# Expert stage: deeper row and output buffering, with the output scaling moved one pipeline step later on the scalar engine

A Trainium2 kernel in raw Bass, reviewed for correctness before it was run.

## The reference

~~~python
import numpy as np
import jax
import jax.numpy as jnp
def _softmax(x, axis=-1):
    return jax.nn.softmax(x, axis=axis)
def _gelu(x):
    return jax.nn.gelu(x, approximate=True)
def _silu(x):
    return jax.nn.silu(x)
def _sigmoid(x):
    return jax.nn.sigmoid(x)
def _layernorm(x, axis=-1, eps=1e-05):
    m = jnp.mean(x, axis=axis, keepdims=True)
    v = jnp.var(x, axis=axis, keepdims=True)
    return (x - m) / jnp.sqrt(v + eps)
def _scatter_add(tgt, idx, src, axis=0):
    return tgt.at[idx].add(src)
def _segment_sum(src, seg, n):
    return jax.ops.segment_sum(src, seg, n)
kernel_name = 'mk_conv_attn_hybrid_d2_conv_nchw256_r2_8558f2'
def setup_inputs(seed: int=0):
    np.random.seed(seed)
    _w = jnp.asarray
    def _rec_inputs():
        import jax
        import jax.numpy as jnp
        _gk = jax.random.key(seed)
        x = 7.22e-05 + 1 * jax.random.normal(jax.random.fold_in(_gk, 1), (8, 128, 32, 32), jnp.float32)
        return x
    x = _rec_inputs()
    def _L0_conv_setup():
        import jax, jax.numpy as jnp
        import numpy as np
        C = 128
        G = 8
        K = 9
        DWK = 3
        OFFSET_SCALE = 1.0
        N, H, W = (8, 32, 32)
        key = jax.random.key(seed)
        ks = jax.random.split(key, 6)
        def init(k, shape, fan):
            return jax.random.normal(k, shape, jnp.float32) * fan ** (-0.5)
        return {'x': jax.random.normal(ks[0], (N, C, H, W), jnp.float32), 'dw_w': init(ks[1], (C, 1, DWK, DWK), DWK * DWK), 'dw_b': jnp.zeros((C,), jnp.float32), 'om_w': init(ks[2], (G * K * 3, C), C) * 0.01, 'om_b': jnp.zeros((G * K * 3,), jnp.float32), 'vp_w': init(ks[3], (C, C), C), 'vp_b': jnp.zeros((C,), jnp.float32), 'op_w': init(ks[4], (C, C), C)}
    _L0_conv_all = _L0_conv_setup()
    _L0_conv_in = {k: v for k, v in _L0_conv_all.items() if k in ('dw_w', 'dw_b', 'om_w', 'om_b', 'vp_w', 'vp_b', 'op_w')}
    del _L0_conv_all
    def _L1_attn_setup():
        import jax, jax.numpy as jnp
        import numpy as np
        E = 128
        H = 8
        DK = 32
        DV = E // H
        LB = 32
        LF = 32
        WIN = LB + LF + 1
        NEG = -1000000000.0
        def _layer_norm(x, g, b, eps=1e-05):
            m = jnp.mean(x, axis=-1, keepdims=True)
            v = jnp.var(x, axis=-1, keepdims=True)
            return (x - m) * jax.lax.rsqrt(v + eps) * g + b
        def _local_rel_attention(x, Wq, bq, Wk, bk, Wv, bv, Wo, bo, rel_bias):
            B, S, _ = x.shape
            q = (x @ Wq + bq).reshape(B, S, H, DK).transpose(0, 2, 1, 3)
            k = (x @ Wk + bk).reshape(B, S, H, DK).transpose(0, 2, 1, 3)
            v = (x @ Wv + bv).reshape(B, S, H, DV).transpose(0, 2, 1, 3)
            kp = jnp.pad(k, ((0, 0), (0, 0), (LB, LF), (0, 0)))
            vp = jnp.pad(v, ((0, 0), (0, 0), (LB, LF), (0, 0)))
            scale = 1.0 / np.sqrt(DK)
            scores = jnp.stack([jnp.einsum('bhsd,bhsd->bhs', q, kp[:, :, w:w + S]) for w in range(WIN)], axis=-1) * scale
            scores = scores + rel_bias[None, :, None, :]
            key_pos = jnp.arange(S)[:, None] + jnp.arange(WIN)[None, :] - LB
            valid = (key_pos >= 0) & (key_pos < S)
            scores = jnp.where(valid[None, None], scores, NEG)
            p = jax.nn.softmax(scores, axis=-1)
            out = sum((p[..., w, None] * vp[:, :, w:w + S, :] for w in range(WIN)))
            out = out.transpose(0, 2, 1, 3).reshape(B, S, H * DV)
            return out @ Wo + bo
        key = jax.random.key(seed)
        ks = jax.random.split(key, 8)
        B, S = (4, 4096)
        s_in = 1.0 / np.sqrt(E)
        inp = {'x': jax.random.normal(ks[0], (B, S, E), jnp.float32), 'Wq': jax.random.normal(ks[1], (E, H * DK), jnp.float32) * s_in, 'bq': jnp.zeros((H * DK,), jnp.float32), 'Wk': jax.random.normal(ks[2], (E, H * DK), jnp.float32) * s_in, 'bk': jnp.zeros((H * DK,), jnp.float32), 'Wv': jax.random.normal(ks[3], (E, H * DV), jnp.float32) * s_in, 'bv': jnp.zeros((H * DV,), jnp.float32), 'Wo': jax.random.normal(ks[4], (H * DV, E), jnp.float32) * s_in, 'bo': jnp.zeros((E,), jnp.float32), 'rel_bias': jax.random.normal(ks[5], (H, WIN), jnp.float32) * 0.02, 'ln1_g': jnp.ones((E,), jnp.float32), 'ln1_b': jnp.zeros((E,), jnp.float32), 'W_lin': jax.random.normal(ks[6], (E, E), jnp.float32) * s_in, 'b_lin': jnp.zeros((E,), jnp.float32), 'ln2_g': jnp.ones((E,), jnp.float32), 'ln2_b': jnp.zeros((E,), jnp.float32)}
        return inp
    _L1_attn_all = _L1_attn_setup()
    _L1_attn_in = {k: v for k, v in _L1_attn_all.items() if k in ('Wq', 'bq', 'Wk', 'bk', 'Wv', 'bv', 'Wo', 'bo', 'rel_bias', 'ln1_g', 'ln1_b', 'W_lin', 'b_lin', 'ln2_g', 'ln2_b')}
    del _L1_attn_all
    def _L1_ffn_setup():
        import jax, jax.numpy as jnp
        import numpy as np
        TOP_K = 2
        LN_EPS = 1e-05
        key = jax.random.key(seed)
        ks = jax.random.split(key, 8)
        B, S, D, E, H = (16, 512, 128, 8, 512)
        x = jax.random.normal(ks[0], (B, S, D), dtype=jnp.float32)
        Wr = jax.random.normal(ks[1], (D, E), dtype=jnp.float32) * 0.1
        br = jnp.zeros((E,), dtype=jnp.float32)
        ln_g = jnp.ones((E, D), dtype=jnp.float32)
        ln_b = jnp.zeros((E, D), dtype=jnp.float32)
        W1 = jax.random.normal(ks[2], (E, D, H), dtype=jnp.float32) * (1.0 / np.sqrt(D))
        b1 = jnp.zeros((E, H), dtype=jnp.float32)
        W2 = jax.random.normal(ks[3], (E, H, D), dtype=jnp.float32) * (1.0 / np.sqrt(H))
        b2 = jnp.zeros((E, D), dtype=jnp.float32)
        return {'x': x, 'Wr': Wr, 'br': br, 'ln_g': ln_g, 'ln_b': ln_b, 'W1': W1, 'b1': b1, 'W2': W2, 'b2': b2}
    _L1_ffn_all = _L1_ffn_setup()
    _L1_ffn_in = {k: v for k, v in _L1_ffn_all.items() if k in ('Wr', 'br', 'ln_g', 'ln_b', 'W1', 'b1', 'W2', 'b2')}
    del _L1_ffn_all
    return {'x': x, 'L0_conv_dw_w': _L0_conv_in['dw_w'], 'L0_conv_dw_b': _L0_conv_in['dw_b'], 'L0_conv_om_w': _L0_conv_in['om_w'], 'L0_conv_om_b': _L0_conv_in['om_b'], 'L0_conv_vp_w': _L0_conv_in['vp_w'], 'L0_conv_vp_b': _L0_conv_in['vp_b'], 'L0_conv_op_w': _L0_conv_in['op_w'], 'L1_attn_Wq': _L1_attn_in['Wq'], 'L1_attn_bq': _L1_attn_in['bq'], 'L1_attn_Wk': _L1_attn_in['Wk'], 'L1_attn_bk': _L1_attn_in['bk'], 'L1_attn_Wv': _L1_attn_in['Wv'], 'L1_attn_bv': _L1_attn_in['bv'], 'L1_attn_Wo': _L1_attn_in['Wo'], 'L1_attn_bo': _L1_attn_in['bo'], 'L1_attn_rel_bias': _L1_attn_in['rel_bias'], 'L1_attn_ln1_g': _L1_attn_in['ln1_g'], 'L1_attn_ln1_b': _L1_attn_in['ln1_b'], 'L1_attn_W_lin': _L1_attn_in['W_lin'], 'L1_attn_b_lin': _L1_attn_in['b_lin'], 'L1_attn_ln2_g': _L1_attn_in['ln2_g'], 'L1_attn_ln2_b': _L1_attn_in['ln2_b'], 'L1_ffn_Wr': _L1_ffn_in['Wr'], 'L1_ffn_br': _L1_ffn_in['br'], 'L1_ffn_ln_g': _L1_ffn_in['ln_g'], 'L1_ffn_ln_b': _L1_ffn_in['ln_b'], 'L1_ffn_W1': _L1_ffn_in['W1'], 'L1_ffn_b1': _L1_ffn_in['b1'], 'L1_ffn_W2': _L1_ffn_in['W2'], 'L1_ffn_b2': _L1_ffn_in['b2']}
def reference(x, L0_conv_dw_w, L0_conv_dw_b, L0_conv_om_w, L0_conv_om_b, L0_conv_vp_w, L0_conv_vp_b, L0_conv_op_w, L1_attn_Wq, L1_attn_bq, L1_attn_Wk, L1_attn_bk, L1_attn_Wv, L1_attn_bv, L1_attn_Wo, L1_attn_bo, L1_attn_rel_bias, L1_attn_ln1_g, L1_attn_ln1_b, L1_attn_W_lin, L1_attn_b_lin, L1_attn_ln2_g, L1_attn_ln2_b, L1_ffn_Wr, L1_ffn_br, L1_ffn_ln_g, L1_ffn_ln_b, L1_ffn_W1, L1_ffn_b1, L1_ffn_W2, L1_ffn_b2):
    import jax
    import jax.numpy as jnp
    def _L0_conv_ref(x, dw_w, dw_b, om_w, om_b, vp_w, vp_b, op_w):
        import jax, jax.numpy as jnp
        import numpy as np
        C = 128
        G = 8
        K = 9
        DWK = 3
        OFFSET_SCALE = 1.0
        N, H, W = (8, 32, 32)
        n, c, h, w = x.shape
        cg = c // G
        L = h * w
        xf = x.transpose(0, 2, 3, 1).reshape(n, L, c)
        value = (xf @ vp_w.T + vp_b).reshape(n, L, G, cg)
        om_in = jax.lax.conv_general_dilated(x, dw_w, (1, 1), 'SAME', feature_group_count=c, dimension_numbers=('NCHW', 'OIHW', 'NCHW')) + dw_b[None, :, None, None]
        om = om_in.transpose(0, 2, 3, 1).reshape(n, L, c) @ om_w.T + om_b
        om = om.reshape(n, h, w, G, K * 3)
        off = om[..., :2 * K].reshape(n, h, w, G, K, 2) * OFFSET_SCALE
        mask = om[..., 2 * K:]
        d = jnp.arange(-1, 2, dtype=jnp.float32)
        dy, dx = jnp.meshgrid(d, d, indexing='ij')
        base = jnp.stack([dy.ravel(), dx.ravel()], -1)
        py = jnp.arange(h, dtype=jnp.float32).reshape(1, h, 1, 1, 1) + base[:, 0].reshape(1, 1, 1, 1, K) + off[..., 0]
        px = jnp.arange(w, dtype=jnp.float32).reshape(1, 1, w, 1, 1) + base[:, 1].reshape(1, 1, 1, 1, K) + off[..., 1]
        y0 = jnp.floor(py)
        x0 = jnp.floor(px)
        ty = py - y0
        tx = px - x0
        y0i = y0.astype(jnp.int32)
        x0i = x0.astype(jnp.int32)
        def gather(yi, xi, wgt):
            valid = (yi >= 0) & (yi < h) & (xi >= 0) & (xi < w)
            idx = jnp.clip(yi, 0, h - 1) * w + jnp.clip(xi, 0, w - 1)
            idx = idx.transpose(0, 1, 2, 4, 3).reshape(n, L * K, G)[..., None]
            g = jnp.take_along_axis(value, idx, axis=1)
            g = g.reshape(n, h, w, K, G, cg).transpose(0, 1, 2, 4, 3, 5)
            return g * (wgt * valid)[..., None]
        sampled = gather(y0i, x0i, (1 - ty) * (1 - tx)) + gather(y0i, x0i + 1, (1 - ty) * tx) + gather(y0i + 1, x0i, ty * (1 - tx)) + gather(y0i + 1, x0i + 1, ty * tx)
        out = jnp.einsum('nhwgk,nhwgkc->nhwgc', mask, sampled)
        out = out.reshape(n, L, c) @ op_w.T
        return out.reshape(n, h, w, c).transpose(0, 3, 1, 2)
    def _L1_attn_ref(x, Wq, bq, Wk, bk, Wv, bv, Wo, bo, rel_bias, ln1_g, ln1_b, W_lin, b_lin, ln2_g, ln2_b):
        import jax, jax.numpy as jnp
        import numpy as np
        E = 128
        H = 8
        DK = 32
        DV = E // H
        LB = 32
        LF = 32
        WIN = LB + LF + 1
        NEG = -1000000000.0
        def _layer_norm(x, g, b, eps=1e-05):
            m = jnp.mean(x, axis=-1, keepdims=True)
            v = jnp.var(x, axis=-1, keepdims=True)
            return (x - m) * jax.lax.rsqrt(v + eps) * g + b
        def _local_rel_attention(x, Wq, bq, Wk, bk, Wv, bv, Wo, bo, rel_bias):
            B, S, _ = x.shape
            q = (x @ Wq + bq).reshape(B, S, H, DK).transpose(0, 2, 1, 3)
            k = (x @ Wk + bk).reshape(B, S, H, DK).transpose(0, 2, 1, 3)
            v = (x @ Wv + bv).reshape(B, S, H, DV).transpose(0, 2, 1, 3)
            kp = jnp.pad(k, ((0, 0), (0, 0), (LB, LF), (0, 0)))
            vp = jnp.pad(v, ((0, 0), (0, 0), (LB, LF), (0, 0)))
            scale = 1.0 / np.sqrt(DK)
            scores = jnp.stack([jnp.einsum('bhsd,bhsd->bhs', q, kp[:, :, w:w + S]) for w in range(WIN)], axis=-1) * scale
            scores = scores + rel_bias[None, :, None, :]
            key_pos = jnp.arange(S)[:, None] + jnp.arange(WIN)[None, :] - LB
            valid = (key_pos >= 0) & (key_pos < S)
            scores = jnp.where(valid[None, None], scores, NEG)
            p = jax.nn.softmax(scores, axis=-1)
            out = sum((p[..., w, None] * vp[:, :, w:w + S, :] for w in range(WIN)))
            out = out.transpose(0, 2, 1, 3).reshape(B, S, H * DV)
            return out @ Wo + bo
        res = _local_rel_attention(x, Wq, bq, Wk, bk, Wv, bv, Wo, bo, rel_bias)
        xs = _layer_norm(x + res, ln1_g, ln1_b)
        res = jax.nn.relu(xs @ W_lin + b_lin)
        xs = _layer_norm(xs + res, ln2_g, ln2_b)
        return xs
    def _L1_ffn_ref(x, Wr, br, ln_g, ln_b, W1, b1, W2, b2):
        import jax, jax.numpy as jnp
        import numpy as np
        TOP_K = 2
        LN_EPS = 1e-05
        B, S, D = x.shape
        N = B * S
        xt = x.reshape(N, D)
        logits = xt @ Wr + br
        probs = jax.nn.softmax(logits, axis=-1)
        top_p, top_idx = jax.lax.top_k(probs, TOP_K)
        weights = top_p / top_p.sum(axis=-1, keepdims=True)
        mu = xt.mean(axis=-1, keepdims=True)
        var = ((xt - mu) ** 2).mean(axis=-1, keepdims=True)
        xn = (xt - mu) * jax.lax.rsqrt(var + LN_EPS)
        xe = xn[None, :, :] * ln_g[:, None, :] + ln_b[:, None, :]
        h = jax.nn.gelu(jnp.einsum('end,edh->enh', xe, W1) + b1[:, None, :], approximate=False)
        y = jnp.einsum('enh,ehd->end', h, W2) + b2[:, None, :]
        y_tok = jnp.transpose(y, (1, 0, 2))
        sel = jnp.take_along_axis(y_tok, top_idx[:, :, None], axis=1)
        out = (weights[:, :, None] * sel).sum(axis=1)
        return out.reshape(B, S, D)
    def _gn(v, G=32, eps=1e-05):
        B_, C_, H_, W_ = v.shape
        g = v.reshape(B_, G, C_ // G, H_, W_)
        m = jnp.mean(g, axis=(2, 3, 4), keepdims=True)
        s = jnp.var(g, axis=(2, 3, 4), keepdims=True)
        return ((g - m) / jnp.sqrt(s + eps)).reshape(v.shape)
    def _ln_c(v, eps=1e-06):
        m = jnp.mean(v, axis=1, keepdims=True)
        s = jnp.var(v, axis=1, keepdims=True)
        return (v - m) / jnp.sqrt(s + eps)
    def _ln_t(v, eps=1e-05):
        m = jnp.mean(v, axis=-1, keepdims=True)
        s = jnp.var(v, axis=-1, keepdims=True)
        return (v - m) / jnp.sqrt(s + eps)
    def _to_tokens(v):
        B_, C_, H_, W_ = v.shape
        return v.reshape(B_, C_, H_ * W_).transpose(0, 2, 1)
    def _from_tokens(t, like):
        B_, C_, H_, W_ = like.shape
        return t.transpose(0, 2, 1).reshape(B_, C_, H_, W_)
    x = x + _L0_conv_ref(_gn(x), L0_conv_dw_w, L0_conv_dw_b, L0_conv_om_w, L0_conv_om_b, L0_conv_vp_w, L0_conv_vp_b, L0_conv_op_w)
    t = _to_tokens(x)
    t = t + _L1_attn_ref(_ln_t(t), L1_attn_Wq, L1_attn_bq, L1_attn_Wk, L1_attn_bk, L1_attn_Wv, L1_attn_bv, L1_attn_Wo, L1_attn_bo, L1_attn_rel_bias, L1_attn_ln1_g, L1_attn_ln1_b, L1_attn_W_lin, L1_attn_b_lin, L1_attn_ln2_g, L1_attn_ln2_b)
    t = t + _L1_ffn_ref(_ln_t(t), L1_ffn_Wr, L1_ffn_br, L1_ffn_ln_g, L1_ffn_ln_b, L1_ffn_W1, L1_ffn_b1, L1_ffn_W2, L1_ffn_b2)
    x = _from_tokens(t, x)
    return x
_drawn_inputs = setup_inputs
def setup_inputs(seed=0):
    import zlib
    import numpy as np
    out = dict(_drawn_inputs(seed))
    spreads = {'L0_conv_dw_b': (0.0, 0.761),
     'L0_conv_om_b': (0.0, 0.1),
     'L0_conv_vp_b': (0.0, 0.1),
     'L1_attn_bq': (0.0, 0.354),
     'L1_attn_bk': (0.0, 0.8),
     'L1_attn_bv': (0.0, 0.1),
     'L1_attn_bo': (0.0, 0.1),
     'L1_attn_ln1_g': (1.0, 0.2),
     'L1_attn_ln1_b': (0.0, 0.1),
     'L1_attn_b_lin': (0.0, 0.1),
     'L1_attn_ln2_g': (1.0, 0.2),
     'L1_attn_ln2_b': (0.0, 0.1),
     'L1_ffn_br': (0.0, 0.1),
     'L1_ffn_ln_g': (1.0, 0.2),
     'L1_ffn_ln_b': (0.0, 0.319),
     'L1_ffn_b1': (0.0, 0.311),
     'L1_ffn_b2': (0.0, 0.1)}
    factors = {'L1_attn_rel_bias': 7.079}
    for name, (base, spread) in spreads.items():
        noise = np.random.default_rng([zlib.crc32(name.encode()), seed]).standard_normal(out[name].shape)
        drawn = base * np.exp(spread * noise) if base else spread * noise
        out[name] = jnp.asarray(drawn.astype(out[name].dtype))
    for name, factor in factors.items():
        out[name] = (out[name] * factor).astype(out[name].dtype)
    return out
~~~

## The kernel before

This version passed the check below.

Parts that the change does not touch are left out, as marked.

~~~python
from contextlib import ExitStack
import concourse.bass as bass
from concourse import mybir
ALU = mybir.AluOpType
ACT = mybir.ActivationFunctionType
AX = mybir.AxisListType
F32 = mybir.dt.float32
I32 = mybir.dt.int32
BF16 = mybir.dt.bfloat16
U32 = mybir.dt.uint32
P = 128
IMAGES, SIDE = 8, 32
PIX = SIDE * SIDE
TOK = IMAGES * PIX
CH = 512
HALF = SIDE // 2
NCH = TOK // CH
TPC = CH // P
GROUPS, CG, K = 8, 16, 9
GK = GROUPS * K
WIN5 = 25
PAD3, PAD5 = SIDE + 2, SIDE + 4
HEADS, DK, DV = 8, 32, 16
REACH = 32
QB = 64
UNITS = PIX // (2 * QB)
EXPERTS, HID = 8, 512
HC = HID // P
NEG = -1e9
REGION = TOK + P
BLOCKS = 2 * TOK // P + EXPERTS
SPARE = EXPERTS
SLOTS = EXPERTS * REGION + SPARE * P
PADS = EXPERTS + SPARE
ROW = P + 4
EPS = 1e-5
# ... lines 37 to 42 left out
def sb(nc, st, name, shape, dt=F32):
    return st.enter_context(nc.sbuf_tensor(name, shape, dt))
def ps(nc, st, name, shape=(P, CH), dt=F32):
    return st.enter_context(nc.psum_tensor(name, list(shape), dt))
def sem(nc, st, name):
    return st.enter_context(nc.semaphore(name))
def front(nc, d, X, VP, OM, flag):
    with ExitStack() as st:
# ... lines 51 to 88 left out
        with nc.Block() as block:
# ... lines 90 to 104 left out
            def _(act):
# ... lines 106 to 110 left out
                def image(n, j, first):
# ... lines 112 to 114 left out
                    act.activation(xnp[j][:, 1:1 + SIDE, 1:1 + SIDE],
                                   X[:, bass.ds(n * PIX, PIX)].rearrange("p (a b) -> p a b", a=SIDE),
                                   ACT.Identity, bias=nb[:, bass.ds(n, 1)],
                                   scale=rs[:, bass.ds(n, 1)]).then_inc(normed, 1)
                    for h in range(2):
                        act.wait_ge(val_done, n * 2 + h + 1)
# ... lines 121 to 212 left out
def sample_fast(nc, d, X, VP, OM):
    ROWS = 3 * GROUPS * 5
    with ExitStack() as st:
# ... lines 216 to 220 left out
        A = sb(nc, st, "s_A", [P, TPC, GROUPS, WIN5])
        MY = sb(nc, st, "s_MY", [P, 3, TPC, GK])
        PR = sb(nc, st, "s_PR", [P, 3, 3, TPC, GK])
        rest = sb(nc, st, "s_rest", [P, TPC, 5, GROUPS * 5])
        parts = sb(nc, st, "s_parts", [P, TPC, 5, 3, GROUPS * 5], BF16)
        AT = [sb(nc, st, f"s_AT{j}", [ROWS, 5, CH], BF16) for j in range(2)]
# ... lines 227 to 229 left out
        NB = 4
# ... lines 231 to 252 left out
        NPE, NPO = (WIN5 + 1) // 2, WIN5 // 2
        STEPS = 5
        with nc.Block() as block:
# ... lines 256 to 282 left out
            def _(act):
                act.wait_ge(w_in, 48)
                act.wait_ge(zeroed, 1)
                act.activation(ident[:], identf[:], ACT.Copy).then_inc(cast, 1)
                act.activation(sel[:], self32[:], ACT.Copy).then_inc(cast, 1)
                def chunk(c, j, first):
                    act.wait_ge(coef, c * 9 + 9)
                    if not (isinstance(c, int) and c == 0):
                        act.wait_ge(turned, c * 3)
                    for t in range(TPC):
                        act.activation(parts[:, t, :, 0].rearrange("p q (g b) -> p q g b", b=5),
                                       A[:, t].rearrange("p g (q b) -> p q g b", b=5),
                                       ACT.Copy).then_inc(high, 1)
                    act.wait_ge(left, c * TPC + TPC)
                    act.activation(parts[:, :, :, 1], rest[:], ACT.Copy).then_inc(mid, 1)
                    act.activation(A[:].rearrange("p t g w -> p (t g w)"),
                                   zero[:].to_broadcast([P, TPC * GROUPS * WIN5]), ACT.Copy)\
# ... lines 300 to 302 left out
                    for q in range(0, 5, 2):
                        act.wait_ge(turned, c * 3 + q // 2 + 1)
                        w = min(2, 5 - q)
                        act.activation(AT[j][:, q:q + w], p_tr[(q // 2) % 2][0:ROWS, 0:w], ACT.Copy)\
                           .then_inc(stored, 1)
                chunk(0, 0, True)
                chunk(1, 1, True)
                with act.Fori(1, IMAGES) as n:
                    chunk(n * 2, 0, False)
                    chunk(n * 2 + 1, 1, False)
            @block.vector
            def _(dve):
                def weights(c, first):
# ... lines 316 to 318 left out
                    dve.scalar_tensor_tensor(MY[:, 2], oy, 0.0, m, ALU.max, ALU.mult)
                    dve.scalar_tensor_tensor(MY[:, 0], oy, 0.0, m, ALU.min, ALU.mult).then_inc(step, 1)
                    dve.wait_ge(step, b + 1)
                    dve.tensor_tensor(MY[:, 1], m, MY[:, 2], ALU.subtract).then_inc(step, 1)
                    dve.wait_ge(step, b + 2)
                    dve.tensor_tensor(MY[:, 1], MY[:, 1], MY[:, 0], ALU.add).then_inc(step, 1)
                    dve.wait_ge(step, b + 3)
                    for r in range(3):
                        dve.scalar_tensor_tensor(PR[:, r, 2], ox, 0.0, MY[:, r], ALU.max, ALU.mult)
                    for r in range(3):
                        ins = dve.scalar_tensor_tensor(PR[:, r, 0], ox, 0.0, MY[:, r], ALU.min, ALU.mult)
                    ins.then_inc(step, 1)
                    dve.wait_ge(step, b + 4)
                    flat = "p r t k -> p r (t k)"
                    dve.tensor_tensor(PR[:, :, 1].rearrange(flat), MY[:].rearrange(flat),
                                      PR[:, :, 2].rearrange(flat), ALU.subtract).then_inc(step, 1)
                    dve.wait_ge(step, b + 5)
                    dve.tensor_tensor(PR[:, :, 1].rearrange(flat), PR[:, :, 1].rearrange(flat),
                                      PR[:, :, 0].rearrange(flat), ALU.add)
# ... lines 338 to 360 left out
                def multiply(c, n, h, taps):
                    for t in taps:
                        dve.wait_ge(bc, c * WIN5 + t + 1)
                        m = t // 2
                        if t % 2 == 0:
                            out = prod_pe[m % 3]
                            if m >= 3 or m == 0:
                                dve.wait_ge(opm, c * NPE + max(m - 2, 0))
                        else:
                            out = prod_pool[m % 3]
                            if m >= 3 or m == 0:
                                dve.wait_ge(summed, c * (NPO - 1) + max(m - 3, min(m, 1)))
                        y, x = t // 5, t % 5
# ... lines 374 to 386 left out
                with dve.Fori(0, IMAGES - 1) as n:
                    for h in range(2):
                        c = n * 2 + h
                        multiply(c, n, h, range(0, 12))
                        weights(c + 1, False)
                        multiply(c, n, h, range(12, 15))
                        split_rest(c + 1)
# ... lines 394 to 398 left out
                multiply(c, n, 0, range(0, 12))
                weights(c + 1, False)
                multiply(c, n, 0, range(12, 15))
                split_rest(c + 1)
# ... lines 403 to 409 left out
            def _(pe):
                pe.wait_ge(cast, 2)
                LAG = 3
                def turn(c):
                    pe.wait_ge(low, c + 1)
                    for q in range(5):
                        if q == 4 :
                            pe.wait_ge(stored, c * 3 + 1)
                        if q == 0 and not (isinstance(c, int) and c == 0):
                            pe.wait_ge(stored, c * 3)
                        for t in range(TPC):
                            last = pe.transpose(p_tr[(q // 2) % 2][0:ROWS, q % 2, t * P:(t + 1) * P],
                                                parts[:, t, q].rearrange("p a b -> p (a b)"), ident[:])
                        if q % 2 or q == 4:
                            last.then_inc(turned, 1)
                def spread(c, j, t):
                    if t % 10 == 0:
                        pe.wait_ge(stored, c * 3 + t // 10 + 1)
                    if not (isinstance(c, int) and c * WIN5 + t < NB):
                        pe.wait_ge(mul, c * WIN5 + t - (NB - 1))
                    pe.matmul(p_bc[t % NB][:], sel[:, t % 5, :], AT[j][:, t // 5, :],
                              start=True, stop=True).then_inc(bc, 1)
                def project(c, j, m):
                    pe.wait_ge(mul, c * WIN5 + 2 * m + 1)
                    pe.matmul(p_out[j][:], opT[:], prod_pe[m % 3][:], start=(m == 0), stop=False)\
                      .then_inc(opm, 1)
                def chunk(c, j, first, last):
                    if not first:
                        pe.wait_ge(resid, c - 1)
                    for t in range(WIN5 + LAG):
                        if t < WIN5:
                            spread(c, j, t)
                        if t == WIN5 - 2 and not last:
                            turn(c + 1)
                        if t >= LAG and (t - LAG) % 2 == 0:
                            project(c, j, (t - LAG) // 2)
                    pe.wait_ge(summed, (c + 1) * (NPO - 1))
                    pe.matmul(p_out[j][:], opT[:], acc[j][:], start=False, stop=True).then_inc(outp, 1)
                turn(0)
                chunk(0, 0, True, False)
                chunk(1, 1, True, False)
                with pe.Fori(1, IMAGES - 1) as n:
                    chunk(n * 2, 0, False, False)
                    chunk(n * 2 + 1, 1, False, False)
                chunk(NCH - 2, 0, False, False)
                chunk(NCH - 1, 1, False, True)
def sample_general(nc, d, X, VP, OM, flag):
    TPI = PIX // P
    with ExitStack() as st:
# ... lines 459 to 464 left out
        W = [sb(nc, st, f"g_W{a}", [P, GK, SIDE]) for a in range(2)]
        outer = sb(nc, st, "g_outer", [P, SIDE, SIDE])
        AG = sb(nc, st, "g_AG", [P, PIX])
        AGT = sb(nc, st, "g_AGT", [P, TPI, P])
        VC = sb(nc, st, "g_VC", [P, PIX])
        VT = sb(nc, st, "g_VT", [P, TPI, P])
        S = sb(nc, st, "g_S", [P, P])
        ST = sb(nc, st, "g_ST", [P, P])
# ... lines 473 to 479 left out
        vout = sem(nc, st, "g_vout")
        step = sem(nc, st, "g_step")
        dist = sem(nc, st, "g_dist")
        tent = sem(nc, st, "g_tent")
# ... lines 484 to 493 left out
        with nc.Block() as block:
# ... lines 495 to 505 left out
            def _(dve):
                far = dve.value_load(flag[0:1, 0:1])
                with dve.If(far > 0):
                    dve.wait_ge(w_in, 16 * (IMAGES + 5))
                    with dve.Fori(0, IMAGES) as n:
# ... lines 511 to 514 left out
                        with dve.Fori(0, TPI) as t:
                            c = n * TPI + t
                            for a in range(2):
                                dve.scalar_tensor_tensor(
                                    pos[:, a], OM[:, bass.ds(c, 1), a * GK:(a + 1) * GK]
                                    .rearrange("p o k -> p (o k)"), pix[:, bass.ds(t, 1), a]
                                    , kern[:, a], ALU.add, ALU.add).then_inc(step, 1)
                            dve.wait_ge(step, c * 2 + 2)
                            for a in range(2):
                                dve.tensor_tensor(
# ... lines 525 to 558 left out
            def _(act):
                far = act.value_load(flag[0:1, 0:1])
                with act.If(far > 0):
                    with act.Fori(0, IMAGES) as n:
                        for h in range(2):
                            act.wait_ge(vturn, n + 1)
                            act.activation(VT[:, h * 4:h * 4 + 4].rearrange("p m c -> p (m c)"), p_tr[h][:],
                                           ACT.Copy).then_inc(vout, 1)
                        with act.Fori(0, TPI) as t:
                            c = n * TPI + t
                            for a in range(2):
                                act.wait_ge(dist, c * 2 + a + 1)
                                act.activation(W[a][:], W[a][:], ACT.Abs).then_inc(moved, 1)
                                act.wait_ge(moved, c * (2 + 2 * GROUPS) + a + 1)
                                act.activation(W[a][:], W[a][:], ACT.Relu, bias=1.0, scale=-1.0)\
                                   .then_inc(tent, 1)
                            with act.Fori(0, GROUPS) as g:
                                cg = c * GROUPS + g
                                act.wait_ge(applied, cg)
                                for h in range(2):
                                    act.wait_ge(turned, cg * 2 + h + 1)
                                    act.activation(AGT[:, h * 4:h * 4 + 4].rearrange("p m c -> p (m c)"),
                                                   p_tr[h][:], ACT.Copy).then_inc(moved, 1)
                act.nop()
            @block.tensor
# ... lines 584 to 618 left out
def token_norm(nc, d, X, XA):
    with ExitStack() as st:
# ... lines 621 to 634 left out
        with nc.Block() as block:
# ... lines 636 to 656 left out
            def _(act):
                act.preload_act_table_set("natural_log_exp_and_others")
                act.wait_ge(cleared, 3)
                with act.Fori(0, NCH // 4) as i:
# ... lines 661 to 666 left out
                    for k in range(4):
                        act.wait_ge(logged, i * 4 + k + 1)
                        act.activation(sq[k][:], sq[k][:], ACT.Exp, scale=-0.5).then_inc(inverted, 1)
            @block.vector
            def _(dve):
# ... lines 672 to 679 left out
def attention(nc, d, XA):
    PADA = PIX + 2 * REACH
    NBLK = PIX // QB
    VW = DV + 1
    with ExitStack() as st:
# ... lines 685 to 694 left out
        XS = [sb(nc, st, f"a_XS{j}", [P, PADA]) for j in range(2)]
        QT = [sb(nc, st, f"a_QT{j}", [P, 2, PIX]) for j in range(2)]
        KT = [sb(nc, st, f"a_KT{j}", [P, 2, PADA]) for j in range(2)]
        V = [sb(nc, st, f"a_V{j}", [P, NBLK, HEADS, VW]) for j in range(2)]
        E = [sb(nc, st, f"a_E{b}", [P, HEADS, P]) for b in range(2)]
        PT = [sb(nc, st, f"a_PT{b}", [P, HEADS, P]) for b in range(2)]
        nm = sb(nc, st, "a_nm", [P, 2, HEADS])
        rsum = sb(nc, st, "a_rsum", [P, 2, HEADS])
        O = [sb(nc, st, f"a_O{b}", [P, P]) for b in range(2)]
        OT = [sb(nc, st, f"a_OT{j}", [P, PIX]) for j in range(2)]
# ... lines 705 to 729 left out
        NPM = 14
        VHEAD = {r * 2 + hh: hh * 4 + r for r in range(4) for hh in range(2)}
        U2 = 2 * UNITS
        with nc.Block() as block:
# ... lines 734 to 862 left out
            def _(act):
# ... lines 864 to 878 left out
                def copy_pt(g, u):
                    act.wait_ge(turned, (g + u) * 2 + 2)
                    if u >= 2:
                        act.wait_ge(mixed, g + u - 1)
                    act.activation(PT[u % 2][:, 4:8, :], p_t[:, 1], ACT.Copy).then_inc(pt_act, 1)
                def copy_out(g, u):
                    act.wait_ge(oturned, g + u + 1)
                    act.activation(OT[u // UNITS][:, (u % UNITS) * P:(u % UNITS + 1) * P],
                                   p_o[:, HEADS * VW:HEADS * VW + P], ACT.Copy).then_inc(ostored, 1)
                with act.Fori(0, IMAGES // 2) as i:
                    n, g = i * 2, i * U2
# ... lines 890 to 903 left out
            def _(dve):
# ... lines 905 to 928 left out
                def copy_pt(g, u):
# ... lines 930 to 932 left out
                    dve.tensor_copy(PT[u % 2][:, 0:4, :], p_t[:, 0]).then_inc(pt_dve, 1)
                def scale(g, u):
                    dve.wait_ge(mixed, g + u + 1)
                    if u >= 2:
# ... lines 937 to 950 left out
                with dve.Fori(0, IMAGES // 2) as i:
# ... lines 952 to 956 left out
                    for u in range(U2 + 2):
# ... lines 958 to 963 left out
                        if 1 <= u <= U2:
                            scale(g, u - 1)
                        if u - 2 == UNITS - 1:
                            output(n, 0)
                    output(n + 1, 1)
def middle(nc, d, X, XA, table, slots):
    W4 = 4
    NT = W4 * TPC
    GRP = NCH // W4
    NPE, NACT, NDVE = 12, 17, 7
    with ExitStack() as st:
# ... lines 975 to 988 left out
        part = sb(nc, st, "m_part", [P, 1])
        blk = sb(nc, st, "m_blk", [P, BLOCKS])
        eps = sb(nc, st, "m_eps", [P, 1])
        sq = [sb(nc, st, f"m_sq{k}", [P, CH]) for k in range(W4)]
        xs = [sb(nc, st, f"m_xs{k}", [P, CH]) for k in range(W4)]
        y = [sb(nc, st, f"m_y{k}", [P, CH]) for k in range(W4)]
        LG = [sb(nc, st, f"m_LG{k}", [P, CH]) for k in range(W4)]
        pay = [sb(nc, st, f"m_pay{c}", [P, NT, ROW]) for c in range(2)]
        LT = sb(nc, st, "m_LT", [P, NT, EXPERTS])
# ... lines 998 to 1015 left out
        iblk = sb(nc, st, "m_iblk", [P, EXPERTS], I32)
        past = sb(nc, st, "m_past", [P, BLOCKS])
        etab = sb(nc, st, "m_etab", [P, BLOCKS])
        rtab = sb(nc, st, "m_rtab", [P, BLOCKS])
        p_a = [ps(nc, st, f"m_pa{k}") for k in range(W4)]
        p_v = [ps(nc, st, f"m_pv{k}") for k in range(W4)]
# ... lines 1022 to 1039 left out
        NW = 16
        NR = 19
# ... lines 1042 to 1049 left out
        with nc.Block() as block:
# ... lines 1051 to 1141 left out
            def _(act):
# ... lines 1143 to 1145 left out
                with act.Fori(0, GRP) as i:
                    for s in range(NACT):
                        for k in range(W4):
# ... lines 1149 to 1160 left out
                            elif s in (2, 7, 10, 13):
                                act.wait_ge(act_stage, act_at(i, s - 1, k))
                                ins = act.activation(sq[k][:], sq[k][:], ACT.Exp, scale=-0.5)
                            elif s == 14:
                                act.wait_ge(pe_stage, pe_at(i, 9, k))
                                ins = act.activation(LG[k][0:EXPERTS, :], p_a[k][0:EXPERTS, :], ACT.Identity,
                                                     bias=br[:])
                            elif s == 15:
# ... lines 1169 to 1173 left out
                                ins = act.activation(pay[0][:, k * TPC:(k + 1) * TPC, 0:P],
                                                     p_a[k][:].rearrange("p (t c) -> p t c", t=TPC), ACT.Copy)
                            else:
                                ins = act.activation(pay[1][:, k * TPC:(k + 1) * TPC, 0:P],
                                                     p_a[k][:].rearrange("p (t c) -> p t c", t=TPC), ACT.Copy)
                            ins.then_inc(act_stage, 1)
            @block.vector
# ... lines 1181 to 1266 left out
                    dve.tensor_tensor(pay[1][:, :, P + 1:P + 2], sm[:].rearrange("p (t o) -> p t o", o=1),
                                      ex[:].rearrange("p (t o) -> p t o", o=1), ALU.mult).then_inc(labelled, 1)
                    dve.wait_ge(route, r + 18)
                    dve.tensor_copy(pos[:], fpos[:]).then_inc(labelled, 1)
                    dve.wait_ge(labelled, i * 2 + 2)
                    dve.tensor_copy(dif[:, 0:1], sm[:, 0:1]).then_inc(route, 1)
                dve.tensor_tensor(fend[:, 0:EXPERTS], total[:], region[:], ALU.add).then_inc(doubled, 1)
                dve.tensor_copy(fend[:, EXPERTS:], spare[:]).then_inc(doubled, 1)
                dve.tensor_scalar(iblk[:], total[:], float(P - 1), None, ALU.add).then_inc(doubled, 1)
                dve.wait_ge(doubled, 3)
                dve.tensor_scalar(end[:], fend[:], part[:], None, ALU.add).then_inc(final, 1)
                dve.tensor_scalar(iblk[:], iblk[:], 7, None, ALU.arith_shift_right).then_inc(doubled, 1)
                dve.wait_ge(doubled, 4)
                dve.tensor_copy(nblk[:, 0, :], iblk[:]).then_inc(doubled, 1)
                dve.memset(etab[:], 0.0).then_inc(doubled, 1)
                dve.tensor_scalar(rtab[:], blk[:], float(P), None, ALU.mult).then_inc(doubled, 1)
                dve.wait_ge(doubled, 7)
                dve.tensor_scalar(nblk[:, 2, :], nblk[:, 0, :], -float(P), float(REGION), ALU.mult, ALU.add)
                dve.tensor_copy(nblk[:, 1, 0:1], nblk[:, 0, 0:1]).then_inc(doubled, 1)
                for e in range(1, EXPERTS):
                    dve.wait_ge(doubled, 7 + e)
                    dve.tensor_tensor(nblk[:, 1, e:e + 1], nblk[:, 1, e - 1:e], nblk[:, 0, e:e + 1], ALU.add)\
                       .then_inc(doubled, 1)
                n = 7 + EXPERTS
                for e in range(EXPERTS):
                    dve.wait_ge(doubled, n)
                    dve.tensor_scalar(past[:], blk[:], nblk[:, 1, e:e + 1], None, ALU.is_ge).then_inc(doubled, 1)
                    dve.wait_ge(doubled, n + 1)
                    dve.tensor_tensor(etab[:], etab[:], past[:], ALU.add)
                    dve.scalar_tensor_tensor(rtab[:], past[:], nblk[:, 2, e:e + 1], rtab[:], ALU.mult, ALU.add)\
                       .then_inc(doubled, 1)
                    n += 2
                dve.wait_ge(doubled, n)
                dve.tensor_copy(table[:, 0, :], rtab[0:1, :]).then_inc(final, 1)
                dve.tensor_scalar(table[:, 1, :], etab[0:1, :], float(EXPERTS - 1), None, ALU.min)\
                   .then_inc(final, 1)
def experts(nc, d, table, slots, picks):
    with ExitStack() as st:
        ident = sb(nc, st, "e_ident", [P, P])
        w1 = sb(nc, st, "e_w1", [P, EXPERTS, HID])
        w2 = sb(nc, st, "e_w2", [P, EXPERTS, HC * P])
        lng = sb(nc, st, "e_lng", [P, EXPERTS])
        lnb = sb(nc, st, "e_lnb", [P, EXPERTS])
        b1 = sb(nc, st, "e_b1", [P, EXPERTS, HC])
        b2 = sb(nc, st, "e_b2", [P, EXPERTS, P])
        NBX = 4
        rows = [sb(nc, st, f"e_rows{j}", [P, ROW]) for j in range(NBX)]
        xT = [sb(nc, st, f"e_xT{j}", [P, P]) for j in range(2)]
        hp = [sb(nc, st, f"e_hp{j}", [P, HID]) for j in range(2)]
        hT = [sb(nc, st, f"e_hT{j}", [P, HC, P]) for j in range(2)]
        yb = [sb(nc, st, f"e_yb{j}", [P, P]) for j in range(2)]
        yw = [sb(nc, st, f"e_yw{j}", [P, P]) for j in range(NBX)]
        p_x = [ps(nc, st, f"e_px{j}") for j in range(2)]
        p_h = [ps(nc, st, f"e_ph{j}") for j in range(2)]
        p_t = [ps(nc, st, f"e_pt{j}") for j in range(2)]
        p_y = [ps(nc, st, f"e_py{j}") for j in range(2)]
        w_in = sem(nc, st, "e_w_in")
        folded = sem(nc, st, "e_folded")
        bsum = sem(nc, st, "e_bsum")
        rows_in = [sem(nc, st, f"e_rows_in{j}") for j in range(NBX)]
        x_turned = sem(nc, st, "e_x_turned")
        x_out = sem(nc, st, "e_x_out")
        up = sem(nc, st, "e_up")
        up_out = sem(nc, st, "e_up_out")
        h_turned = sem(nc, st, "e_h_turned")
        gelu = sem(nc, st, "e_gelu")
        down = sem(nc, st, "e_down")
        biased = sem(nc, st, "e_biased")
        weighted = sem(nc, st, "e_weighted")
        sent = [sem(nc, st, f"e_sent{j}") for j in range(NBX)]
        cleared = sem(nc, st, "e_cleared")
        ticked = sem(nc, st, "e_ticked")
        NW = 7
        with nc.Block() as block:
            @block.sync
            def _(sp):
                for dst, src in ((ident, "c_ident"), (w1, "w1"), (w2, "w2"), (lng, "ln_g"), (lnb, "ln_b"),
                                 (b1, "b1")):
                    sp.dma_start(dst[:], d[src]).then_inc(w_in, 16)
                sp.dma_start(b2[:].rearrange("p e c -> p (e c)"), d["b2_row"].partition_broadcast(P))\
                  .then_inc(w_in, 16)
                def load(b, j, first):
                    if not first:
                        sp.wait_ge(sent[j], (b // NBX if isinstance(b, int) else None or 0) * 16)
                    row = sp.value_load(table[0:1, 0, bass.ds(b, 1)], min_val=0, max_val=SLOTS - P)
                    sp.dma_start(rows[j][:], slots[bass.ds(row, P), :]).then_inc(rows_in[j], 16)
                for b in range(NBX):
                    load(b, b, True)
                with sp.Fori(1, BLOCKS // NBX) as i:
                    for j in range(NBX):
                        sp.wait_ge(sent[j], i * 16)
                        load(i * NBX + j, j, True)
            @block.gpsimd
            def _(pool):
                tick = sb(nc, st, "e_tick", [1, 2])
                nc.gpsimd.memset(tick[:], 0.0).then_inc(cleared, 1)
                pool.wait_ge(cleared, 1)
                with pool.Fori(0, BLOCKS // NBX) as i:
                    for j in range(NBX):
                        pool.wait_ge(ticked, i * NBX + j)
# ... lines 1367 to 1369 left out
                        nc.gpsimd.indirect_dma_start(
                            out=picks, out_offset=bass.IndirectOffsetOnAxis(
                                ap=rows[j][:, P:P + 1].bitcast(U32), axis=0),
                            in_=yw[j][:], in_offset=None).then_inc(sent[j], 16)
                for j in range(NBX):
                    pool.wait_ge(sent[j], 16 * (BLOCKS // NBX))
            @block.tensor
            def _(pe):
                pe.wait_ge(w_in, 16 * NW)
                for e in range(EXPERTS):
                    for q in range(HC):
                        last = pe.matmul(p_x[0][:, e * HC + q:e * HC + q + 1], w1[:, e, q * P:(q + 1) * P],
                                         lnb[:, e:e + 1], start=True, stop=True)
                last.then_inc(bsum, 1)
                pe.wait_ge(folded, EXPERTS + 1)
                def turn_x(b, j, i):
                    pe.wait_ge(rows_in[j], (i + 1) * 16)
                    pe.transpose(p_x[j % 2][:, 0:P], rows[j][:, 0:P], ident[:]).then_inc(x_turned, 1)
                def first(b, j):
                    e = pe.value_load(table[0:1, 1, bass.ds(b, 1)], min_val=0, max_val=EXPERTS - 1)
                    pe.wait_ge(x_out, b + 1)
                    pe.matmul(p_h[j % 2][:], xT[j % 2][:], w1[:, bass.ds(e, 1), :].rearrange("p o h -> p (o h)"),
                              start=True, stop=True).then_inc(up, 1)
                def turn_h(b, j):
                    pe.wait_ge(up_out, b + 1)
                    for q in range(HC):
                        last = pe.transpose(p_t[j % 2][:, q * P:(q + 1) * P], hp[j % 2][:, q * P:(q + 1) * P],
                                            ident[:])
                    last.then_inc(h_turned, 1)
                def second(b, j):
                    e = pe.value_load(table[0:1, 1, bass.ds(b, 1)], min_val=0, max_val=EXPERTS - 1)
                    pe.wait_ge(gelu, b + 1)
                    for q in range(HC):
                        last = pe.matmul(p_y[j % 2][:, 0:P], hT[j % 2][:, q, :],
                                         w2[:, bass.ds(e, 1), q * P:(q + 1) * P].rearrange("p o h -> p (o h)"),
                                         start=(q == 0), stop=(q == HC - 1))
                    last.then_inc(down, 1)
                def step(s, j, i, lo=0, hi=BLOCKS):
                    if hi:
                        turn_x(s, j, i)
                    for back, stage in ((1, first), (2, turn_h), (3, second)):
                        if back >= lo and (not isinstance(s, int) or 0 <= s - back < BLOCKS):
                            stage(s - back, (j - back) % NBX)
                for s in range(NBX):
                    step(s, s, 0)
                with pe.Fori(1, BLOCKS // NBX) as i:
                    for j in range(NBX):
                        step(i * NBX + j, j, i)
                for s in range(BLOCKS, BLOCKS + 3):
                    step(s, s % NBX, 0, hi=0)
            @block.scalar
            def _(act):
                act.wait_ge(folded, EXPERTS + 1)
                def scale_out(b, j, first):
                    act.wait_ge(biased, b + 1)
                    act.activation(yw[j][:], yb[j % 2][:], ACT.Copy, scale=rows[j][:, P + 1:P + 2])\
                       .then_inc(weighted, 1)
                def gelus(b, j):
                    e = act.value_load(table[0:1, 1, bass.ds(b, 1)], min_val=0, max_val=EXPERTS - 1)
                    act.wait_ge(h_turned, b + 1)
                    for q in range(HC):
                        ins = act.activation(hT[j % 2][:, q, :], p_t[j % 2][:, q * P:(q + 1) * P], ACT.Gelu,
                                             bias=b1[:, bass.ds(e, 1), q:q + 1].rearrange("p o h -> p (o h)"))
                    ins.then_inc(gelu, 1)
                def step(s, j):
                    if not isinstance(s, int) or s < BLOCKS:
                        gelus(s, j)
                    if not isinstance(s, int) or s >= 1:
                        scale_out(s - 1, (j - 1) % NBX, False)
                for s in range(NBX):
                    step(s, s)
                with act.Fori(1, BLOCKS // NBX) as i:
                    for j in range(NBX):
                        step(i * NBX + j, j)
                step(BLOCKS, 0)
            @block.vector
            def _(dve):
                dve.wait_ge(w_in, 16 * NW)
                dve.wait_ge(bsum, 1)
                for e in range(EXPERTS):
                    dve.tensor_scalar(w1[:, e, :], w1[:, e, :], lng[:, e:e + 1], None, ALU.mult).then_inc(folded, 1)
                dve.tensor_tensor(b1[:].rearrange("p e q -> p (e q)"), b1[:].rearrange("p e q -> p (e q)"),
                                  p_x[0][:, 0:EXPERTS * HC], ALU.add).then_inc(folded, 1)
                def copy_x(b, j):
                    dve.wait_ge(x_turned, b + 1)
                    dve.tensor_copy(xT[j % 2][:], p_x[j % 2][:, 0:P]).then_inc(x_out, 1)
                def copy_h(b, j):
                    dve.wait_ge(up, b + 1)
                    dve.tensor_copy(hp[j % 2][:], p_h[j % 2][:]).then_inc(up_out, 1)
                def add_bias(b, j):
                    e = dve.value_load(table[0:1, 1, bass.ds(b, 1)], min_val=0, max_val=EXPERTS - 1)
                    dve.wait_ge(down, b + 1)
                    dve.tensor_tensor(yb[j % 2][:], p_y[j % 2][:, 0:P],
                                      b2[:, bass.ds(e, 1), :].rearrange("p o c -> p (o c)"), ALU.add)\
                       .then_inc(biased, 1)
                def step(s, j):
                    for back, stage in ((0, copy_x), (1, copy_h), (3, add_bias)):
                        if not isinstance(s, int) or 0 <= s - back < BLOCKS:
                            stage(s - back, (j - back) % NBX)
                for s in range(NBX):
                    step(s, s)
                with dve.Fori(1, BLOCKS // NBX) as i:
                    for j in range(NBX):
                        step(i * NBX + j, j)
                for s in range(BLOCKS, BLOCKS + 3):
                    step(s, s % NBX)
def combine(nc, d, X, picks, out):
    NB = 3
    with ExitStack() as st:
        ident = sb(nc, st, "c_identity", [P, P])
        y = [[sb(nc, st, f"c_y{c}{j}", [P, TPC, P]) for j in range(NB)] for c in range(2)]
        o = [sb(nc, st, f"c_o{j}", [P, CH]) for j in range(NB)]
        p_t = [ps(nc, st, f"c_pt{j}") for j in range(NB)]
        w_in = sem(nc, st, "c_w_in")
        y_in = [sem(nc, st, f"c_y_in{j}") for j in range(NB)]
        both = sem(nc, st, "c_both")
        turned = sem(nc, st, "c_turned")
        added = sem(nc, st, "c_added")
        stored = [sem(nc, st, f"c_stored{j}") for j in range(NB)]
        with nc.Block() as block:
            @block.sync
            def _(sp):
                sp.dma_start(ident[:], d["c_ident"]).then_inc(w_in, 16)
                for c in range(NCH):
                    j = c % NB
                    if c >= NB:
                        sp.wait_ge(turned, c - NB + 1)
                    for k in range(2):
                        src = picks[k * TOK + c * CH:k * TOK + (c + 1) * CH, :]
                        sp.dma_start(y[k][j][:], src.rearrange("(t p) c -> p t c", p=P)).then_inc(y_in[j], 16)
            @block.vector
            def _(dve):
                for c in range(NCH + 1):
                    if c < NCH:
                        j = c % NB
                        dve.wait_ge(y_in[j], 32 * (c // NB + 1))
                        dve.tensor_tensor(y[0][j][:], y[0][j][:], y[1][j][:], ALU.add).then_inc(both, 1)
                    if c:
# ... lines 1508 to 1541 left out
def program(nc, d, out, dbg=None):
    with ExitStack() as st:
        X = sb(nc, st, "X", [P, TOK])
        with ExitStack() as st1:
            VP = sb(nc, st1, "VP", [P, IMAGES, PAD5, PAD5])
            OM = sb(nc, st1, "OM", [P, TOK // P, 3 * GK])
# ... lines 1548 to 1552 left out
            if dbg: dbg("fast", dict(X=X))
        table = sb(nc, st, "table", [1, 2, BLOCKS], I32)
        with ExitStack() as st1:
            XA = sb(nc, st1, "XA", [P, IMAGES, PIX + 2 * REACH])
# ... lines 1557 to 1560 left out
            slots = nc.dram_tensor("slots", [SLOTS, ROW], F32, kind="Internal").ap()
            picks = nc.dram_tensor("picks", [2 * TOK + PADS * P, P], F32, kind="Internal").ap()
# ... lines 1563 to 1566 left out
def arrays_of(inp):
# ... lines 1568 to 1615 left out
    n["c_partition"] = np.arange(P, dtype=np.float32).reshape(P, 1)
    n["c_block"] = np.broadcast_to(np.arange(BLOCKS, dtype=np.float32), (P, BLOCKS)).copy()
    n["c_number"] = np.broadcast_to(np.arange(EXPERTS, dtype=np.float32), (P, EXPERTS)).copy()
    n["c_line"] = np.broadcast_to(np.arange(SIDE, dtype=np.float32), (P, SIDE)).copy()
    tok = np.arange(PIX).reshape(PIX // P, P).T
    n["c_pixel"] = np.stack([tok // SIDE, tok % SIDE], -1).astype(np.float32)
    point = np.tile(np.arange(K), GROUPS)
# ... lines 1623 to 1625 left out
def kernel(**inputs):
    import numpy as np
    import concourse.bacc as bacc
    from concourse.bass_utils import run_bass_kernel_spmd
    nc = bacc.Bacc("TRN2", target_bir_lowering=False, num_devices=1)
    arrays = arrays_of(inputs)
    d = {k: nc.dram_tensor("in_" + k, list(a.shape), mybir.dt.from_np(a.dtype), kind="ExternalInput").ap()
         for k, a in arrays.items()}
    out = nc.dram_tensor("out", [IMAGES, P, PIX], F32, kind="ExternalOutput").ap()
# ... lines 1635 to 1638 left out
~~~

## The change

The change gives the expert stage more slack between its engines. The row ring, the weighted-output ring and their semaphores grow from four slots to eight, and the biased result `yb` gets one buffer per slot. The scalar engine then scales block `s - 2` after the gelus of block `s`, instead of block `s - 1`. It therefore need not stall on the vector engine's most recent bias add before it starts the next gelus.

~~~diff
--- before.py
+++ after.py
@@ -1308,14 +1308,14 @@
         lng = sb(nc, st, "e_lng", [P, EXPERTS])
         lnb = sb(nc, st, "e_lnb", [P, EXPERTS])
         b1 = sb(nc, st, "e_b1", [P, EXPERTS, HC])
         b2 = sb(nc, st, "e_b2", [P, EXPERTS, P])
-        NBX = 4
+        NBX = 8
         rows = [sb(nc, st, f"e_rows{j}", [P, ROW]) for j in range(NBX)]
         xT = [sb(nc, st, f"e_xT{j}", [P, P]) for j in range(2)]
         hp = [sb(nc, st, f"e_hp{j}", [P, HID]) for j in range(2)]
         hT = [sb(nc, st, f"e_hT{j}", [P, HC, P]) for j in range(2)]
-        yb = [sb(nc, st, f"e_yb{j}", [P, P]) for j in range(2)]
+        yb = [sb(nc, st, f"e_yb{j}", [P, P]) for j in range(NBX)]
         yw = [sb(nc, st, f"e_yw{j}", [P, P]) for j in range(NBX)]
         p_x = [ps(nc, st, f"e_px{j}") for j in range(2)]
         p_h = [ps(nc, st, f"e_ph{j}") for j in range(2)]
         p_t = [ps(nc, st, f"e_pt{j}") for j in range(2)]
@@ -1421,9 +1421,9 @@
             def _(act):
                 act.wait_ge(folded, EXPERTS + 1)
                 def scale_out(b, j, first):
                     act.wait_ge(biased, b + 1)
-                    act.activation(yw[j][:], yb[j % 2][:], ACT.Copy, scale=rows[j][:, P + 1:P + 2])\
+                    act.activation(yw[j][:], yb[j][:], ACT.Copy, scale=rows[j][:, P + 1:P + 2])\
                        .then_inc(weighted, 1)
                 def gelus(b, j):
                     e = act.value_load(table[0:1, 1, bass.ds(b, 1)], min_val=0, max_val=EXPERTS - 1)
                     act.wait_ge(h_turned, b + 1)
@@ -1433,16 +1433,17 @@
                     ins.then_inc(gelu, 1)
                 def step(s, j):
                     if not isinstance(s, int) or s < BLOCKS:
                         gelus(s, j)
-                    if not isinstance(s, int) or s >= 1:
-                        scale_out(s - 1, (j - 1) % NBX, False)
+                    if not isinstance(s, int) or s >= 2:
+                        scale_out(s - 2, (j - 2) % NBX, False)
                 for s in range(NBX):
                     step(s, s)
                 with act.Fori(1, BLOCKS // NBX) as i:
                     for j in range(NBX):
                         step(i * NBX + j, j)
-                step(BLOCKS, 0)
+                for s in range(BLOCKS, BLOCKS + 2):
+                    step(s, s % NBX)
             @block.vector
             def _(dve):
                 dve.wait_ge(w_in, 16 * NW)
                 dve.wait_ge(bsum, 1)
@@ -1458,9 +1459,9 @@
                     dve.tensor_copy(hp[j % 2][:], p_h[j % 2][:]).then_inc(up_out, 1)
                 def add_bias(b, j):
                     e = dve.value_load(table[0:1, 1, bass.ds(b, 1)], min_val=0, max_val=EXPERTS - 1)
                     dve.wait_ge(down, b + 1)
-                    dve.tensor_tensor(yb[j % 2][:], p_y[j % 2][:, 0:P],
+                    dve.tensor_tensor(yb[j][:], p_y[j % 2][:, 0:P],
                                       b2[:, bass.ds(e, 1), :].rearrange("p o c -> p (o c)"), ALU.add)\
                        .then_inc(biased, 1)
                 def step(s, j):
                     for back, stage in ((0, copy_x), (1, copy_h), (3, add_bias)):
~~~

## The check

The check is the build for the chip, then a run in the instruction-level simulator with its race detector on. The run must end, and the outputs must be finite and agree with the reference within bounds. The ways it can end:

A. it passes
B. a data race: two accesses to the same memory (SBUF, PSUM or DRAM) that nothing orders, a PSUM bank conflict among them
C. a semaphore race: a wait that different increments can meet, or an increment or clear that is not ordered with a wait and can change what the wait sees
D. deadlock or hang: instructions wait on each other for ever, whether the build finds the cycle, the simulator stops, or the run times out
E. NaN or inf turns up in an output or on the way
F. wrong values: finite, but they differ from the reference by more than the check allows
G. a read of memory that was never written or still holds another tile's data, or an access out of bounds
H. the build refuses the kernel: no space, an operand or instruction that the hardware rules do not allow, or a check of the builder such as low-precision accumulation
I. the chip stops the program with an error

## The review, before the run

**Counts.** `BLOCKS = 2 * 8192 // 128 + 8 = 136`, and 136 / 8 = 17, so no block is dropped. Every `% 2` index keeps its parity because `NBX` stays even. On the scalar engine, trips 0..7 scale blocks 0..5, the loop covers 6..133, and the new tail at s = 136, 137 scales 134 (slot 6) and 135 (slot 7). `weighted` reaches 136. Each `sent[j]` reaches 16 * 17, with one scatter in flight per slot, and `rows_in[j]` behaves the same way.

**Deadlock.** `gelus(s)` needs `turn_x(s+2)`, because `turn_h(s)` comes after it in PE step s+2. That load needs block s-6 sent, and `scale_out(s-6)` is long past. Four slots would have closed a cycle with the new lag; eight do not.

**`rows`, `yw`.** The load waits `sp.wait_ge(sent[j], i * 16)`, and `scale_out(b)` depends on that load through `rows_in`, PE and `biased`. Safe, taking the elided Pool lines to wait on `weighted`.

**`yb`.** `add_bias(b)` overwrites what `scale_out(b-8)` read. It waits on `down`, hence `gelus(b)`, which follows `scale_out(b-3)` on the scalar engine. Safe.

**`p_x`, `xT`, `p_h`, `hp`, `p_t`, `hT`.** Their orderings run through `x_out`, `x_turned`, `up_out`, `up`, `gelu` and `h_turned`, and never through `scale_out`. Unchanged.

**Space and numerics.** About 7 KiB per partition is added beside roughly 36 KiB of expert weights and the 32 KiB `X`. Eight semaphores are added. PSUM is unchanged at eight one-bank tensors. The arithmetic is the same.

**`p_y`, the least trusted place.** `second(b)` writes `p_y[b % 2]`, last read by `add_bias(b-2)`. PE never waits on `biased`.

In the old code the cover came through the scalar engine. `gelus(b)` followed `scale_out(b-2)`, whose `act.wait_ge(biased, b + 1)` proved `add_bias(b-2)` finished. `second(b)` then waited `pe.wait_ge(gelu, b + 1)`.

Now `gelus(b)` follows only `scale_out(b-3)`, which proves only `add_bias(b-3)`. The two `p_y` buffers were not deepened along with `yb`.

In the steady state another path covers it. PE step b+3 runs `first(b+2)` before `second(b)`, and `first(b+2)` waits `x_out >= b+3`. `copy_x(b+2)` is in vector step b+2, after `add_bias(b-2)` in step b+1. The kernel already relies on in-order completion within an engine, for example where only the last of several `PR` writes increments `step`. Steady state is ordered.

In the drain that path runs out:
- `second(133)`, s = 136: `first(135)` needs `copy_x(135)`, which follows `add_bias(131)`. Ordered.
- `second(134)`, s = 137: `turn_h(135)` needs `copy_h(135)` in vector step 136, which follows `add_bias(132)`. Ordered.
- `second(135)`, s = 138: no `first` or `turn_h` remains in this step. The latest vector fact PE holds is `up_out >= 136`, from `copy_h(135)`. Vector step 136 issues `copy_h(135)` and then `add_bias(133)`, so the read comes after the increment. The `gelu >= 136` wait leads to `gelus(135)`, preceded by `scale_out(132)` with `biased >= 133`, which proves only `add_bias(132)`. The wait for `biased >= 134` sits in `scale_out(133)`, after `gelus(135)`.

So the PE write of block 135 and the vector read of block 133, both on `p_y[1]`, have no ordering edge. The Trainium skill's PSUM page says hardware does not arbitrate a TensorE write against a VectorE read of one bank and quadrant; it raises a collision.

In time the read probably finishes first, since four transposes and four gelus intervene. Values would then be right, and only a detector that follows semaphore order would object. The kernel's many same-engine waits suggest the detector is that strict.

A 0.16, B 0.77, C 0.02, D 0.02, E 0.005, F 0.01, G 0.005, H 0.005, I 0.005

Forecast: B

## The result

The version failed with a data race.

~~~text
PsumBankConflict: PSUM bank conflict (core 0): PE WRITE(e_py1) and the earlier DVE READ(e_py1) both use PSUM bank 7, partitions 0-31, and nothing orders them: the earlier instruction is DVE instruction #2260 and engine PE is only synchronized with DVE instructions through #2259. Two engines may not access one 2048-byte PSUM bank within the same 32-partition quadrant at the same time, reads included and whether or not their bytes overlap (here partitions 0-127 on DVE and 0-127 on PE): the bank is one single-ported RAM per partition and the hardware does not arbitrate. On trn2 the NEFF runs to completion and NRT reports TRAINIUM_NC_ERROR_TYPE_PSUM_COLLISION (NRT_EXEC_COMPLETED_WITH_ERR, code 1004), a colliding read can return corrupted data and a colliding Activation or DVE write is mostly dropped; measured for every pairing of a PE write, an Activation read or write and a DVE read or write in one block, clean across quadrants and across banks. Order the two with a semaphore wait, or put them on different banks. (neuron-cc's scheduler fences such pairs, in a pass concourse does not run; Tile serializes the accesses to each PSUM bank.)
Prior Instruction I-9762 : DVE TensorTensor out=[dt.float32@e_yb5_set:[[128, 128], [1, 128]]] in=[dt.float32@e_py1_set:[[512, 128], [1, 128]], dt.float32@e_b2_set:R[DVE_tmp_9767][[1024, 128], [1, 128]]] op=AluOpType.add  update:S[e_biased]++1
Current Instruction I-8637 :  PE Matmult out=[dt.float32@e_py1_set:[[512, 128], [1, 128]]] in=[dt.float32@e_w2_set:R[PE_tmp_8635][[4096, 128], [1, 128]], dt.float32@e_hT1_set:[[512, 128], [1, 128]]] start_tensor_calc=True stop_tensor_calc=False tile_size=(128, 128) tile_position=(0, 0) 
~~~

## The repair

A later version passed the same check. Against the failing version:

~~~diff
--- before.py
+++ after.py
@@ -1393,18 +1393,20 @@
                 def turn_h(b, j):
                     pe.wait_ge(up_out, b + 1)
                     for q in range(HC):
                         last = pe.transpose(p_t[j % 2][:, q * P:(q + 1) * P], hp[j % 2][:, q * P:(q + 1) * P],
                                             ident[:])
                     last.then_inc(h_turned, 1)
                 def second(b, j):
                     e = pe.value_load(table[0:1, 1, bass.ds(b, 1)], min_val=0, max_val=EXPERTS - 1)
                     pe.wait_ge(gelu, b + 1)
+                    if not isinstance(b, int) or b >= 2:
+                        pe.wait_ge(biased, b - 1)
                     for q in range(HC):
                         last = pe.matmul(p_y[j % 2][:, 0:P], hT[j % 2][:, q, :],
                                          w2[:, bass.ds(e, 1), q * P:(q + 1) * P].rearrange("p o h -> p (o h)"),
                                          start=(q == 0), stop=(q == HC - 1))
                     last.then_inc(down, 1)
                 def step(s, j, i, lo=0, hi=BLOCKS):
                     if hi:
                         turn_x(s, j, i)
                     for back, stage in ((1, first), (2, turn_h), (3, second)):
~~~

## Why

**The fault.** PE's `second(b)` writes `p_y[j % 2]`, and the vector engine's `add_bias` is the only reader of those two banks. Before block b is written, `add_bias(b-2)` must have finished. PE had no wait on `biased`; its only wait there was `pe.wait_ge(gelu, b + 1)`.

In the passing version that wait was enough by way of a third engine. The scalar engine ran `gelus(b)` after `scale_out(b-2)`, whose `act.wait_ge(biased, b + 1)` proved `add_bias(b-2)` complete. The change replaced `scale_out(s - 1, ...)` with `scale_out(s - 2, ...)`. `gelus(b)` now follows only `scale_out(b-3)`, so `gelu` vouches for one block less. The two `p_y` buffers stayed as they were.

**Why only the end shows it.** Elsewhere another chain happens to cover the pair. PE step b+3 runs `first(b+2)` before `second(b)`. `first(b+2)` waits for `copy_x(b+2)`, which the vector engine issues in step b+2, after `add_bias(b-2)` in step b+1. For block 134, `turn_h(135)` does the same service through `copy_h(135)`, which follows `add_bias(132)`.

Block 135 is written in PE step 138, where only `second` remains. The latest vector event PE has waited for is `copy_h(135)` in vector step 136. `copy_x` is skipped in that step, and `add_bias(133)` comes right after `copy_h(135)`. The gelu of block 135 brings only `biased >= 133`, that is `add_bias(132)`.

**The message.** It names a DVE read of `e_py1` whose output is `e_yb5`, followed by a PE matmul into `e_py1` from `hT1`. Slot 5 holds blocks with b % 8 = 5, and 133 = 16 * 8 + 5; the write two blocks later is 135, an odd block. The message prints no block number, so this is an inference. A gap common to all trips should have been reported first at block 2, against `yb0` and `py0`. PE being synchronized through #2259 while the read is #2260 fits `copy_h(135)` just ahead of `add_bias(133)`.

**The repair.** The two added lines are the whole difference:
`if not isinstance(b, int) or b >= 2:` and `pe.wait_ge(biased, b - 1)`.
`add_bias(b-2)` is the increment that brings `biased` to b-1, and only the vector engine raises it, in block order. The wait therefore states exactly the missing order, and the guard skips blocks 0 and 1, which have no earlier reader.

It adds no cycle: `add_bias(b-2)` needs `second(b-2)`, and the vector work ahead of it, up to `copy_x(b+1)` and `copy_h(b)`, needs `turn_x(b+1)` and `first(b)`; all of these are earlier than `second(b)` in PE order. This is a cure, not a silencing. By the chain above it is redundant on all trips except the last block, where it does the work.

`NBX = 8`, the eight `yb` buffers and the lag of two all survive in the version that passed. They are not faults in themselves; the lag merely removed an ordering that `p_y` depended on.

**Not settled.** Guarding block 135 alone would by this reasoning be enough; not run. The message also does not give the time between the read and the write.

## On a chip

Harm is possible but not shown: by the Trainium skill's PSUM page, a TensorE write that overlaps a VectorE read of the same bank and quadrant raises a collision (status 1004), and the read can return wrong data. In the code, the transposes of block 135 and its four gelus stand between `copy_h(135)`, the last vector event PE waited for, and the write, so the read would probably finish first. That estimate was not run, and nothing in the failing version enforces it.

## The review in hindsight

The forecast was right, and so was the cause. The deciding step was to ask, for `p_y`, which wait proves the previous reader finished: "PE never waits on `biased`." That led to the indirect cover through the scalar engine, and from there to the drain, step by step, instead of stopping at a covered steady state. The pair it named, `second(135)` against `add_bias(133)` on `p_y[1]`, matches the `yb5` and `py1` in the message.

One argument was thin. "The kernel's many same-engine waits suggest the detector is that strict" infers the checker's rule from coding style. The check's own wording of B, two accesses "that nothing orders, a PSUM bank conflict among them", was the better ground. The in-order assumption used to clear the steady state fits the message, which describes PE's knowledge of DVE as a prefix of instructions.

## What to carry to other kernels

When a change moves a wait to a later pipeline step, list every buffer whose reuse that wait protected through a third engine, not only the buffers the change deepens. Then check the drain separately: in the last steps the earlier stages no longer run, and the waits they brought along vanish with them. Where a writer reuses a PSUM bank, a direct wait on the reader's own semaphore, counted for the block that last used that bank (two back here, with two buffers), does not depend on the schedule of other engines.
